# A change to a kernel

A Trainium2 kernel in raw Bass. Each change is traced through the code before it is run; then its result is given, and at the end why.

## The inputs

From the reference program:

~~~python
kernel_name = 'mk_adaln_d1_jaxref_r4_3fd88b'
_drawn_inputs = setup_inputs
def setup_inputs(seed: int=0):
    np.random.seed(seed)
    _w = jnp.asarray
    def _L0_attn_setup():
        import jax, jax.numpy as jnp
        import numpy as np
        D_MODEL = 256
        NHEAD = 16
        D_K = D_MODEL // NHEAD
        MAX_REL = 256
        key = jax.random.key(seed)
        ks = jax.random.split(key, 6)
        B, S = (4, 512)
        s = 1.0 / np.sqrt(D_MODEL)
        x = jax.random.normal(ks[0], (B, S, D_MODEL), dtype=jnp.float32)
        W_qkv = jax.random.normal(ks[1], (D_MODEL, 3 * D_MODEL), dtype=jnp.float32) * s
        b_qkv = jnp.zeros((3 * D_MODEL,), dtype=jnp.float32)
        W_out = jax.random.normal(ks[2], (D_MODEL, D_MODEL), dtype=jnp.float32) * s
        b_out = jnp.zeros((D_MODEL,), dtype=jnp.float32)
        rel_bias = jax.random.normal(ks[3], (2 * MAX_REL + 1, NHEAD), dtype=jnp.float32) * 0.02
        return {'x': x, 'W_qkv': W_qkv, 'b_qkv': b_qkv, 'W_out': W_out, 'b_out': b_out, 'rel_bias': rel_bias}
    _L0_attn_in = _L0_attn_setup()
    def _L0_ffn_setup():
        import jax, jax.numpy as jnp
        import numpy as np
        B, S, H, E, K, I = (4, 512, 256, 8, 2, 1024)
        GATE_EPS = 1e-06
        LN_EPS = 1e-05
        key = jax.random.key(seed)
        k0, k1, k2, k3 = jax.random.split(key, 4)
        x = jax.random.normal(k0, (B, S, H), jnp.float32)
        gate_w = jax.random.normal(k1, (E, H), jnp.float32) * np.float32(np.sqrt(2.0 / (H + E)))
        expert_bias = jnp.zeros((E,), jnp.float32)
        w_up = jax.random.normal(k2, (E, I, H), jnp.float32) * np.float32(np.sqrt(2.0 / (H + I)))
        w_down = jax.random.normal(k3, (E, H, I), jnp.float32) * np.float32(np.sqrt(2.0 / (H + I)))
        return {'x': x, 'gate_w': gate_w, 'expert_bias': expert_bias, 'w_up': w_up, 'w_down': w_down}
    _L0_ffn_in = _L0_ffn_setup()
    _L0_c = _w((lambda *s: np.random.randn(*s).astype(np.float32) * 0.05)(8, 256))
    _L0_wmod = _w((lambda *s: np.random.randn(*s).astype(np.float32) * 0.05)(256, 6 * 256) * 256 ** (-0.5))
    _d = {'L0_attn_x': _L0_attn_in['x'], 'L0_attn_W_qkv': _L0_attn_in['W_qkv'], 'L0_attn_b_qkv': _L0_attn_in['b_qkv'], 'L0_attn_W_out': _L0_attn_in['W_out'], 'L0_attn_b_out': _L0_attn_in['b_out'], 'L0_attn_rel_bias': _L0_attn_in['rel_bias'], 'L0_ffn_gate_w': _L0_ffn_in['gate_w'], 'L0_ffn_expert_bias': _L0_ffn_in['expert_bias'], 'L0_ffn_w_up': _L0_ffn_in['w_up'], 'L0_ffn_w_down': _L0_ffn_in['w_down'], 'L0_c': _L0_c, 'L0_wmod': _L0_wmod}
    _x0 = _d['L0_attn_x']
    _d['L0_attn_x'] = jax.random.normal(jax.random.fold_in(jax.random.key(seed), 1), (8, 512, 256), dtype=_x0.dtype)
    del _x0
    return _d
def setup_inputs(seed=0):
    import zlib
    import numpy as np
    out = dict(_drawn_inputs(seed))
    spreads = {'L0_attn_b_qkv': (0.0, 0.1), 'L0_attn_b_out': (0.0, 0.1), 'L0_ffn_expert_bias': (0.0, 0.1)}
    factors = {'L0_attn_rel_bias': 62.397}
    for name, (base, spread) in spreads.items():
        noise = np.random.default_rng([zlib.crc32(name.encode()), seed]).standard_normal(out[name].shape)
        drawn = base * np.exp(spread * noise) if base else spread * noise
        out[name] = jnp.asarray(drawn.astype(out[name].dtype))
    for name, factor in factors.items():
        out[name] = (out[name] * factor).astype(out[name].dtype)
    return out
~~~

## The kernel

This version passes the check below. Parts that the changes do not touch are left out, as marked.

~~~python
from contextlib import ExitStack
import numpy as np
import concourse.bass as bass
from concourse import mybir
F32 = mybir.dt.float32
BF16 = mybir.dt.bfloat16
I32 = mybir.dt.int32
U32 = mybir.dt.uint32
ALU = mybir.AluOpType
ACT = mybir.ActivationFunctionType
AX = mybir.AxisListType
P = 128
B, S, D = 8, 512, 256
NH, DK = 16, 16
MAXREL = 256
NE, NI = 8, 1024
LN_EPS = 1e-5
GATE_EPS = 1e-6
TB = S // P
DC = D // P
NT = B * TB
# ... lines 22 to 33 left out
def at_least(engine, semaphore, value):
    if not isinstance(value, int) or value > 0:
        engine.wait_ge(semaphore, value)
def apart(engine, passed):
    engine.sem_inc(passed, 1)
def make_identity(pool, ident, zeroed, done):
    pool.memset(ident[:, :], 0.0).then_inc(zeroed, 1)
    pool.wait_ge(zeroed, 1)
# ... lines 42 to 48 stand in the diff
        def sb(name, shape, dt=F32):
            return ctx.enter_context(nc.sbuf_tensor("s_" + name, shape, dt))
        def sem(name):
            return ctx.enter_context(nc.semaphore("s_" + name))
        self.flip = sb("flip", [P, P])
        self.v = sb("v", [P, TB, NH, 2 * DK])
        self.v_next = sb("v_next", [P, TB, D])
        self.qf = sb("qf", [P, 2, S])
        self.rest = sb("rest", [P, S])
        self.parts = sb("parts", [P, 2, PARTS, S], BF16)
        self.qs = sb("qs", [KS, 2, HALF, S], BF16)
        self.ks = sb("ks", [KS, 2, HALF, S], BF16)
        self.split_step, self.split_done, self.v_moved = sem("split_step"), sem("split_done"), sem("v_moved")
        self.parts_out = [sem("parts_out0"), sem("parts_out1")]
        self.stack_in = [sem("stack_in0"), sem("stack_in1")]
        self.h1 = sb("h1", [P, DC, S])
        self.wqkv = sb("wqkv", [P, DC, 3 * D])
        self.wo = sb("wo", [P, DC, D])
        self.gate = sb("gate", [P, DC, NE])
# ... lines 68 to 75 stand in the diff
                         allow_slow_non_contiguous=True).then_inc(self.bq_in, 16)
    def store_parts(self, engine, splits, b, k, k_done):
        of, half = (0 if FOR_NEXT[k][0] == "q" else 1), int(FOR_NEXT[k][1])
        engine.wait_ge(self.split_done, k_done)
# ... lines 80 to 105 left out
def prepare(nc, ahead, x, c_t, wmod, rel_rev, w_qkv, b_qkv, w_out, b_out, gate_t, expert_bias, mod_rows, ext_rows, splits, h1t):
    with ExitStack() as ctx:
        def sb(name, shape, dt=F32):
            return ctx.enter_context(nc.sbuf_tensor("a_" + name, shape, dt))
        def sem(name):
            return ctx.enter_context(nc.semaphore("a_" + name))
        ident, flip, v = ahead.ident, ahead.flip, ahead.v
# ... lines 113 to 117 left out
        rows = sb("rows", [B, 6 * D])
# ... lines 119 to 123 left out
        stats = sb("stats", [P, NT, 6])
        mv = sb("mv", [P, NT, 2])
        rstd = sb("rstd", [P, NT])
        less = sb("less", [P, NT])
        ht = sb("ht", [P, 2, DC, S])
        ps_mod = ctx.enter_context(nc.psum_tensor("a_ps_mod", [P, 512], F32))
        ps_col = ctx.enter_context(nc.psum_tensor("a_ps_col", [P, 512], F32))
        ps_t = ctx.enter_context(nc.psum_tensor("a_ps_t", [P, 2, DC, S], F32))
        ps_q = ctx.enter_context(nc.psum_tensor("a_ps_q", [P, 2, S], F32))
# ... lines 133 to 139 left out
        stats_done, mv_done, rstd_done, less_done, xh_done = (
            sem("stats_done"), sem("mv_done"), sem("rstd_done"), sem("less_done"), sem("xh_done"))
# ... lines 142 to 152 left out
            def load_x(b):
                sp.dma_start(xt[:, b * TB:(b + 1) * TB, :], x[b, :, :].rearrange("(t p) d -> p t d", p=P)).then_inc(x_in[b], 16)
# ... lines 155 to 256 left out
            def moments(b):
                tiles = range(b * TB, (b + 1) * TB)
                dve.wait_ge(x_in[b], 16)
                for t in tiles:
                    dve.bn_stats(stats[:, t, :], xt[:, t, :]).then_inc(stats_done, 1)
                for t in tiles:
                    dve.wait_ge(stats_done, t + 1)
                    dve.bn_aggr(mv[:, t, :], stats[:, t, :]).then_inc(mv_done, 1)
# ... lines 265 to 411 left out
FROM_BEFORE = ("back3", "turn0", "turn1", "out0", "out1", "rows0", "rows1", "logits")
def attention(nc, ahead, logits, x, h1t, mod_rows, ext_rows, splits, w_up_t, w_down_t, w_parts, rest_rows, h2_rows, sums):
    GROUPS = NH // TB
    BY_POOL = TB // 2
    with ExitStack() as ctx:
        def sb(name, shape, dt=F32):
            return ctx.enter_context(nc.sbuf_tensor("b_" + name, shape, dt))
        def sem(name):
            return ctx.enter_context(nc.semaphore("b_" + name))
        ident, flip, qf, rest, parts, qs, ks, v_next, v = (
# ... lines 422 to 425 left out
        ot = sb("ot", [P, S])
        inv = sb("inv", [P, TB, TB])
        on = sb("on", [P, TB, D])
        ont = sb("ont", [P, DC, S])
        xb = sb("xb", [P, TB, D])
        ga = sb("ga", [P, D])
        gab = sb("gab", [P, D])
        gated = sb("gated", [P, TB, D])
        mod2 = sb("mod2", [P, 3 * D])
        stats = sb("stats", [P, TB, 6])
        mv = sb("mv", [P, TB, 2])
        rstd = sb("rstd", [P, TB])
# ... lines 438 to 440 left out
        ps_s = ctx.enter_context(nc.psum_tensor("b_ps_s", [P, 2, S], F32))
        ps_t = ctx.enter_context(nc.psum_tensor("b_ps_t", [P, TB, S], F32))
        ps_o = ctx.enter_context(nc.psum_tensor("b_ps_o", [P, S], F32))
        ps_m = ctx.enter_context(nc.psum_tensor("b_ps_m", [P, S], F32))
        power_set = sem("power_set")
        dve_passed, pool_passed, sp_passed = sem("dve_passed"), sem("pool_passed"), sem("sp_passed")
        x_in = sem("x_in")
        h1, wqkv, wo, gate, b_v, b_o = ahead.h1, ahead.wqkv, ahead.wo, ahead.gate, ahead.b_v, ahead.b_o
        h1_in, w_in, gate_in = ahead.h1_in, ahead.w_in, ahead.gate_in
        parts_out, stack_in = ahead.parts_out, ahead.stack_in
        scored, biased, lower_pool, lower_act = sem("scored"), sem("biased"), sem("lower_pool"), sem("lower_act")
        turned, exped, weighed = sem("turned"), sem("exped"), sem("weighed")
        ot_out, used, freed = sem("ot_out"), sem("used"), sem("freed")
        w_piece_in = [sem("w_piece_in0"), sem("w_piece_in1")]
        stats_done, mv_done, eps_added, rstd_done, centred, h2_done, h2_out = (
            sem("stats_done"), sem("mv_done"), sem("eps_added"), sem("rstd_done"), sem("centred"), sem("h2_done"), sem("h2_out"))
        w_high, w_low, w_stored = sem("w_high"), sem("w_low"), sem("w_stored")
        split_step, split_done, inv_done = ahead.split_step, ahead.split_done, sem("inv_done")
        v_moved = ahead.v_moved
        gab_done, xg_done, gated_done, x1_done, rest_out = (
            sem("gab_done"), sem("xg_done"), sem("gated_done"), sem("x1_done"), sem("rest_out"))
        h2_scaled, rest_done, zeros_set, sums_zeroed = sem("h2_scaled"), sem("rest_done"), sem("zeros_set"), sem("sums_zeroed")
        def uses_of(kind):
            return [(n, u) for n, u in USES
                    if not (kind == "first" and u in FROM_BEFORE) and not (kind == "last" and u in FOR_NEXT)]
        def uses_before(b, kind):
# ... lines 467 to 474 stand in the diff
        block = ctx.enter_context(nc.Block())
        @block.sync
        def _(sp):
            def load_x(b, at):
                at_least(sp, used, at)
                apart(sp, sp_passed)
                at_least(sp, h2_out, b * 16)
                apart(sp, sp_passed)
                at_least(sp, rest_done, b * 2)
                apart(sp, sp_passed)
                sp.dma_start(xb[:, :, :], x[bass.ds(b, 1), :, :].rearrange("b (t p) d -> p (b t) d", p=P)).then_inc(x_in, 16)
                sp.dma_start(ga[:, :], mod_rows[bass.ds(b, 1), 2 * D:3 * D].to_broadcast([P, D])).then_inc(x_in, 16)
                sp.dma_start(mod2[:, :], mod_rows[bass.ds(b, 1), 3 * D:6 * D].to_broadcast([P, 3 * D])).then_inc(x_in, 16)
            def store_h2(b):
                sp.wait_ge(h2_done, (b + 1) * TB)
                apart(sp, sp_passed)
                sp.dma_start(h2_rows[bass.ds(b * S, S), :].rearrange("(t p) d -> p t d", p=P), xb[:, :, :]).then_inc(h2_out, 16)
            def store_rest(b):
                sp.wait_ge(rest_done, b * 2 + 2)
                apart(sp, sp_passed)
                sp.dma_start(rest_rows[bass.ds(b, 1), :, :].rearrange("b (t p) d -> p (b t) d", p=P),
                             gated[:, :, :]).then_inc(rest_out, 16)
            def zero_sums():
                sp.wait_ge(zeros_set, 1)
                for i in range(B):
                    sp.dma_start(sums[i * S:(i + 1) * S, :].rearrange("(p t) d -> p t d", p=P), gated[:, :, :]).then_inc(sums_zeroed, 16)
                sp.dma_start(sums[B * S:, :].rearrange("(p t) d -> p t d", p=P), gated[:, 0:TT, :]).then_inc(sums_zeroed, 16)
# ... lines 502 to 508 left out
                        sp.dma_start(w_raw[:, i, :].rearrange("p (c n) -> p c n", n=D),
                                     w_down_t[bass.ds(b, 1), i * NI // 2:(i + 1) * NI // 2, :].rearrange("e (c p) n -> p (e c) n", p=P)
                                     ).then_inc(w_piece_in[i], 16)
            def store_pieces(b, k):
                sp.wait_ge(w_low, b * 4 + 2 * k + 2)
# ... lines 514 to 519 stand in the diff
                if kind == "first":
                    sp.wait_ge(h1_in, 16)
                    for group in range(2, GROUPS):
                        ahead.load(sp, ext_rows, group)
                load_pieces(b, 0)
                if kind != "last":
                    for k in range(2):
# ... lines 527 to 532 stand in the diff
                    ahead.load_stack(sp, splits, b + 1, 0)
                if kind == "first":
                    zero_sums()
                if kind != "last":
# ... lines 537 to 541 left out
                if kind != "last":
                    sp.wait_ge(scored, (b + 1) * NH * TB)
                    apart(sp, sp_passed)
                    ahead.load_stack(sp, splits, b + 1, 1)
# ... lines 546 to 552 stand in the diff
            sp.wait_ge(rest_out, 16 * B)
            sp.wait_ge(sums_zeroed, 16 * (B + 1))
            sp.wait_ge(w_stored, 16 * 4 * NE)
        @block.gpsimd
        def _(pool):
            def load_h1(b, at):
                at_least(pool, used, at)
                pool.dma_start(h1[:, :, :], h1t[bass.ds(b, 1), :, :, :].rearrange("b p c s -> (b p) c s")).then_inc(h1_in, 16)
            def move_v(b, half, reads):
                pool.wait_ge(freed, reads)
                at_least(pool, weighed, (b - 1) * NH + (half + 1) * HALF)
                apart(pool, pool_passed)
                pool.tensor_copy(v[:, :, half * HALF:(half + 1) * HALF, 0:DK],
                                 v_next[:, :, half * P:(half + 1) * P].rearrange("p t (h d) -> p t h d", d=DK)).then_inc(v_moved, 1)
# ... lines 567 to 589 left out
            def residual(b, j):
                if j == 0:
                    pool.wait_ge(x_in, b * 48 + 48)
                    at_least(pool, xg_done, b * 2)
                    pool.tensor_tensor(gab[:, :], ga[:, :], b_o[:, :], ALU.mult).then_inc(gab_done, 1)
                    pool.wait_ge(gab_done, b + 1)
                pool.tensor_tensor(xb[:, 2 * j:2 * j + 2, :], xb[:, 2 * j:2 * j + 2, :],
                                   gab[:, :].unsqueeze(1).to_broadcast([P, 2, D]), ALU.add).then_inc(xg_done, 1)
            def add_x(b, j):
                pool.wait_ge(gated_done, b * 2 + j + 1)
# ... lines 600 to 612 stand in the diff
                pool.tensor_tensor(gated[:, 2 * j:2 * j + 2, :], gated[:, 2 * j:2 * j + 2, :], by_gate, ALU.add).then_inc(rest_done, 1)
            def deviation(b):
                pool.wait_ge(mv_done, (b + 1) * TB)
                at_least(pool, h2_done, b * TB)
                apart(pool, pool_passed)
                pool.tensor_scalar(rstd[:, :], mv[:, :, 1], LN_EPS, None, ALU.add).then_inc(eps_added, 1)
                pool.wait_ge(eps_added, b + 1)
                pool.tensor_tensor(rstd[:, :], rstd[:, :], power[:, :], ALU.pow).then_inc(rstd_done, 1)
# ... lines 621 to 628 left out
            def beside(b, n, kind):
                first, last = kind == "first", kind == "last"
# ... lines 631 to 656 left out
                if n == 7 and not first:
                    add_x(b - 1, 0)
                if n == 9 and not first:
                    add_x(b - 1, 1)
                if n == 9.5 and not last:
                    split_high(2, (b + 1) * 4 + 2, use(b, kind, "q1") + 1)
                if n == 10 and not last:
                    split_low(2, (b + 1) * 4 + 2)
                if n == 10.5 and not last:
# ... lines 666 to 671 stand in the diff
                    piece_high(b, 2)
                if n == 12.5:
                    piece_high(b, 3)
                if n == 13.5:
# ... lines 676 to 682 left out
                if n == 15.5 and not last:
                    move_v(b + 1, 0, use(b, kind, "v1") + 1)
            def batch(b, kind):
                for n in range(NH):
                    beside(b, n, kind)
                    lower(b, n, 0)
# ... lines 689 to 698 stand in the diff
        @block.scalar
        def _(act):
            def project_out(name, done, at):
                act.wait_ge(used, at + 1)
                at_least(act, split_done, done - 1)
                ahead.project_out(act, name, ps_m[:, :]).then_inc(freed, 1)
            def lower(b, n, t):
                act.wait_ge(biased, (b * NH + n) * TB + t + 1)
                act.activation(sn[:, n % 2, t, :], sn[:, n % 2, t, :], ACT.Identity, bias=mn[:, n % 2, t:t + 1], scale=-1.0
                               ).then_inc(lower_act, 1)
            def exp(h, m, pair):
                act.wait_ge(turned, h * 2 + pair + 1)
                at_least(act, weighed, h - 1)
                act.activation(pt[:, m, 2 * pair:2 * pair + 2, :], ps_t[:, 2 * pair:2 * pair + 2, :], ACT.Exp).then_inc(exped, 1)
            def turn_out(c, at):
                act.wait_ge(used, at + 1)
                act.activation(ont[:, c, :], ps_m[:, :], ACT.Copy).then_inc(freed, 1)
            def outputs(g, at):
                act.wait_ge(weighed, g * TB + TB)
                at_least(act, used, at)
                act.activation(ot[:, :], ps_o[:, :], ACT.Copy).then_inc(ot_out, 1)
# ... lines 720 to 725 left out
            def batch(b, kind):
                for n in range(NH):
# ... lines 728 to 732 left out
                    if n in (10, 14):
                        g = (n - 6) // TB
                        outputs(b * GROUPS + g, use(b, kind, f"back{g - 1}") + 1)
# ... lines 736 to 739 left out
                        lower(b, n, t)
                    read_shared(b, n + 0.5, kind)
                    if kind != "first" or n > 0:
                        exp(h - 1, (n + 1) % 2, 1)
# ... lines 744 to 753 stand in the diff
                k = (b * NH + n) * TB + t
                dve.wait_ge(scored, k + 1)
                at_least(dve, turned, (b * NH + n - 1) * 2)
                apart(dve, dve_passed)
                at = (TB - 1 - t) * P
                dve.tensor_tensor_reduce(sn[:, n % 2, t, :], ps_s[:, t % 2, :], ahead.tile[:, n, at:at + S], -1.0, BIG, ALU.add, ALU.min,
                                         mn[:, n % 2, t:t + 1]).then_inc(biased, 1)
            def values(b, j, at):
                dve.wait_ge(used, at + 1)
                at_least(dve, v_moved, b * 2)
                dve.tensor_tensor(v_next[:, 2 * j:2 * j + 2, :], ps_m[:, :].rearrange("p (t n) -> p t n", n=D),
                                  b_v[:, :].unsqueeze(1).to_broadcast([P, 2, D]), ALU.add).then_inc(freed, 1)
            def back(b, g, at):
                dve.wait_ge(used, at + 1)
                turned_back = ps_m[:, :].rearrange("p (h t w) -> p h t w", h=TB, t=TB)
                dve.reciprocal(inv[:, :, :], turned_back[:, :, :, DK]).then_inc(inv_done, 1)
                dve.wait_ge(inv_done, b * GROUPS + g + 1)
                dve.tensor_tensor(on[:, :, g * TB * DK:(g + 1) * TB * DK].rearrange("p t (h d) -> p h t d", d=DK),
                                  turned_back[:, :, :, 0:DK], inv[:, :, :].unsqueeze(3).to_broadcast([P, TB, TB, DK]),
                                  ALU.mult).then_inc(freed, 1)
            def gate_out(b, j, at):
                dve.wait_ge(used, at + 1)
                dve.wait_ge(x_in, b * 48 + 48)
                at_least(dve, rest_out, b * 16)
                dve.wait_ge(sums_zeroed, 16 * (B + 1))
                dve.tensor_tensor(gated[:, 2 * j:2 * j + 2, :], ps_m[:, :].rearrange("p (t n) -> p t n", n=D),
                                  ga[:, :].unsqueeze(1).to_broadcast([P, 2, D]), ALU.mult).then_inc(freed, 1)
                dve.wait_ge(freed, at + 1)
                dve.sem_inc(gated_done, 1)
            def moments(b, ts):
                dve.wait_ge(x1_done, b * 2 + 2)
                for t in ts:
                    dve.bn_stats(stats[:, t, :], gated[:, t, :]).then_inc(stats_done, 1)
            def collect(b):
                at_least(dve, rstd_done, b)
                dve.wait_ge(stats_done, (b + 1) * TB)
                apart(dve, dve_passed)
                for t in range(TB):
                    dve.bn_aggr(mv[:, t, :], stats[:, t, :]).then_inc(mv_done, 1)
# ... lines 793 to 807 stand in the diff
                dve.tensor_copy(logits[:, bass.ds(b * TB, TB), :],
                                ps_m[:, 0:TB * NE].rearrange("p (t e) -> p t e", e=NE)).then_inc(freed, 1)
            def between(b, n, kind):
                for m, u in uses_of(kind):
                    if m == n and u == "back3":
                        back(b - 1, 3, use(b, kind, u))
                    elif m == n and u[:4] == "back":
                        back(b, int(u[4]), use(b, kind, u))
# ... lines 816 to 839 left out
            def batch(b, kind):
                for n in range(NH):
                    if kind == "first" and n % TB == 0:
                        dve.wait_ge(ahead.loaded[n // TB], 16 * TB)
                    add_bias(b, n, 0)
                    add_bias(b, n, 1)
                    between(b, n, kind)
                    add_bias(b, n, 2)
# ... lines 848 to 861 stand in the diff
                k = (b * NH + n) * TB + t
                at_least(pe, biased, k - 1)
                half, m = n // HALF, n % HALF
                pe.matmul(ps_s[:, t % 2, :], qs[:, half, m, t * P:(t + 1) * P], ks[:, half, m, :],
                          start=True, stop=True).then_inc(scored, 1)
            def turn_scores(h, m, pair):
                at_least(pe, exped, (h - 1) * 2 + pair + 1)
                for t in range(TB):
# ... lines 870 to 874 left out
                    for j in (2 * pair, 2 * pair + 1):
                        mm = pe.transpose(ps_t[:, j, t * P:(t + 1) * P], sn[:, m, t, j * P:(j + 1) * P], ident[:, :])
                mm.then_inc(turned, 1)
            def weigh(b, n):
# ... lines 879 to 884 left out
                for j in range(TB):
                    for t in range(TB):
                        mm = pe.matmul(ps_o[2 * DK * t:2 * DK * (t + 1), n % TB * P:(n % TB + 1) * P], v[:, j, n, :],
                                       pt[:, n % 2, j, t * P:(t + 1) * P], start=(j == 0), stop=(j == TB - 1))
                mm.then_inc(weighed, 1)
            def project(b, name, at):
                at_least(pe, freed, at)
                pe.wait_ge(h1_in, b * 16)
                if name[0] == "v":
                    for t in range(2):
                        for c in range(DC):
                            j = 2 * int(name[1]) + t
                            mm = pe.matmul(ps_m[:, t * D:(t + 1) * D], h1[:, c, j * P:(j + 1) * P], wqkv[:, c, 2 * D:3 * D],
                                           start=(c == 0), stop=(c == DC - 1))
                else:
                    col = ("q0", "q1", "k0", "k1").index(name) * P
                    for c in range(DC):
                        mm = pe.matmul(ps_m[:, :], wqkv[:, c, col:col + P], h1[:, c, :], start=(c == 0), stop=(c == DC - 1))
                mm.then_inc(used, 1)
            def back(g, at):
                pe.wait_ge(ot_out, g + 1)
                at_least(pe, freed, at)
                for i in range(TB):
                    mm = pe.transpose(ps_m[:, i * P:(i + 1) * P], ot[:, i * P:(i + 1) * P], ident[:, :])
                mm.then_inc(used, 1)
            def turn_outputs(c, at):
                at_least(pe, freed, at)
                for t in range(TB):
                    mm = pe.transpose(ps_m[:, t * P:(t + 1) * P], on[:, t, c * P:(c + 1) * P], flip[:, :])
                mm.then_inc(used, 1)
            def project_outputs(j, at):
                at_least(pe, freed, at)
                for t in range(2):
                    for c in range(DC):
                        mm = pe.matmul(ps_m[:, t * D:(t + 1) * D], ont[:, c, (2 * j + t) * P:(2 * j + t + 1) * P], wo[:, c, :],
                                       start=(c == 0), stop=(c == DC - 1))
                mm.then_inc(used, 1)
            def turn_rows(b, c, at):
                pe.wait_ge(h2_done, (b + 1) * TB)
                at_least(pe, freed, at)
                for t in range(TB):
                    mm = pe.transpose(ps_m[:, t * P:(t + 1) * P], xb[:, t, c * P:(c + 1) * P], ident[:, :])
                mm.then_inc(used, 1)
            def route_rows(at):
                at_least(pe, freed, at)
                for t in range(TB):
                    for c in range(DC):
                        mm = pe.matmul(ps_m[:, t * NE:(t + 1) * NE], ont[:, c, t * P:(t + 1) * P], gate[:, c, :],
                                       start=(c == 0), stop=(c == DC - 1))
                mm.then_inc(used, 1)
# ... lines 935 to 955 left out
            def batch(b, kind):
                for n in range(NH):
# ... lines 958 to 971 left out
                    elif kind != "first":
                        weigh(b - 1, n + NH - 2)
                    shared(b, n + 0.5, kind)
            by_batches(batch)
            for pair in range(2):
# ... lines 977 to 990 stand in the diff
STEPS = B * S // ROWS
RUN_TILES = MAX_TILES
LAST = RUN_TILES - 1
assert RUN_TILES % 2 == 1
TABLE = RUN_TILES + 2
SPARE = 2
SLOT, LOADED = range(2)
def load_weights(engine, kept, w_parts, e):
    for k, w in enumerate((kept.wu, kept.wd)):
        engine.dma_start(w[:, e % 2, :, :, :].rearrange("p s c n -> p s (c n)"),
                         w_parts[e, k, :, :, :].rearrange("s p n -> p s n")).then_inc(kept.w_ready[e % 2], 16)
class Kept:
    def __init__(self, nc, ctx):
        def sb(name, shape, dt=F32):
            return ctx.enter_context(nc.sbuf_tensor("k_" + name, shape, dt))
        self.rest = sb("rest", [P, NT, D])
        self.gb = sb("gb", [P, B, D])
        self.w_ready = [ctx.enter_context(nc.semaphore(f"k_w_ready{slot}")) for slot in range(2)]
        self.gates = sb("gates", [P, 2, NT])
        self.rows = sb("rows", [P, 2, NT], U32)
        self.tokens = sb("tokens", [P, TABLE * TT], U32)
        self.places = sb("places", [P, TABLE, 2, TT], U32)
        self.scattered = sb("scattered", [P, 1], I32)
        self.tiles = sb("tiles", [P, 2, TABLE], I32)
        self.filled = sb("filled", [P, NE], I32)
        self.xg = sb("xg", [P, 2, TT, D])
        self.x_in = [ctx.enter_context(nc.semaphore(f"k_x_in{slot}")) for slot in range(2)]
        self.wu = sb("wu", [P, 2, PIECES, DC, NI], BF16)
        self.wd = sb("wd", [P, 2, PIECES, NIC, D], BF16)
def route(nc, kept, logits, rest_rows, mod_rows, e_bias, w_parts, gate_rows, h2_rows):
    FILLS = TABLE * TT
    AT_ONCE = 8
    with ExitStack() as ctx:
        def sb(name, shape, dt=F32):
            return ctx.enter_context(nc.sbuf_tensor("c_" + name, shape, dt))
        def sem(name):
            return ctx.enter_context(nc.semaphore("c_" + name))
        before = sb("before", [P, P], BF16)
# ... lines 1029 to 1039 left out
        both = sb("both", [P, NT, NE], BF16)
# ... lines 1041 to 1050 left out
        index = sb("index", [P, TABLE])
# ... lines 1052 to 1059 left out
        GROUPS = 2 * NT // AT_ONCE
# ... lines 1061 to 1068 left out
        ps_f = ctx.enter_context(nc.psum_tensor("c_ps_f", [P, 512], F32))
        ps_r = ctx.enter_context(nc.psum_tensor("c_ps_r", [P, 2, NT, 2 * NE], F32))
# ... lines 1071 to 1234 left out
def experts(nc, kept, ident, w_parts, h2_rows, gate_rows, sums, out):
    BANKS = 4
    with ExitStack() as ctx:
        def sb(name, shape, dt=F32):
            return ctx.enter_context(nc.sbuf_tensor("d_" + name, shape, dt))
        def sem(name):
            return ctx.enter_context(nc.semaphore("d_" + name))
# ... lines 1242 to 1249 left out
        ps_x = ctx.enter_context(nc.psum_tensor("d_ps_x", [P, 2, DC * ROWS], F32))
        ps_u = ctx.enter_context(nc.psum_tensor("d_ps_u", [P, BANKS, 512], F32))
        ps_y = ctx.enter_context(nc.psum_tensor("d_ps_y", [P, TT, 512], F32))
        y = sb("y", [P, NT, D])
        stats = sb("stats", [P, NT, 6])
        mv = sb("mv", [P, NT, 2])
        rstd = sb("rstd", [P, NT])
# ... lines 1257 to 1260 left out
        x_high, g_high, tokens_set, places_set, pool_passed = (
            sem("x_high"), sem("g_high"), sem("tokens_set"), sem("places_set"), sem("pool_passed"))
        y_out = sem("y_out")
        y_in = [sem(f"y_in{b}") for b in range(B)]
        power_set, stats_done, mv_done, eps_added, rstd_done = (
            sem("power_set"), sem("stats_done"), sem("mv_done"), sem("eps_added"), sem("rstd_done"))
# ... lines 1267 to 1399 left out
            def moments(b):
                dve.wait_ge(y_in[b], 16)
                for t in range(b * TB, (b + 1) * TB):
                    dve.bn_stats(stats[:, t, :], y[:, t, :]).then_inc(stats_done, 1)
                for t in range(b * TB, (b + 1) * TB):
                    dve.wait_ge(stats_done, t + 1)
                    dve.bn_aggr(mv[:, t, :], stats[:, t, :]).then_inc(mv_done, 1)
# ... lines 1407 to 1427 left out
        def _(pe):
# ... lines 1429 to 1436 left out
            def up(t, u, slot, loaded):
                pe.wait_ge(kept.w_ready[slot], loaded)
                for j in range(NIC):
                    n = 0
                    for c in range(DC):
                        for w, x in PRODUCTS:
                            mm = pe.matmul(ps_u[:, j // 2, j % 2 * ROWS:(j % 2 + 1) * ROWS], kept.wu[:, slot, w, c, j * P:(j + 1) * P],
# ... lines 1444 to 1447 left out
            def down(t, u, slot):
                at_least(pe, y_ready, t * TT)
                for j in range(NIC):
                    if j % 2 == 0:
                        pe.wait_ge(g_split, t * BANKS + j // 2 + 1)
                    for i in range(TT):
                        for n, (w, x) in enumerate(PRODUCTS):
                            mm = pe.matmul(ps_y[:, i, 0:D], gp[:, u, x, j * ROWS + i * P:j * ROWS + (i + 1) * P],
# ... lines 1456 to 1477 left out
def adaln_block(nc, x, w_qkv, b_qkv, w_out, b_out, rel_rev, gate_t, expert_bias, w_up_t, w_down_t, c_t, wmod, out):
    def scratch(name, shape, dt=F32):
        return nc.dram_tensor(name, shape, dt, kind="Internal").ap()
    mod_rows = scratch("mod_rows", (B, 6 * D))
    ext_rows = scratch("ext_rows", (NH, EXT))
    h1t = scratch("h1t", (B, P, DC, S))
    splits = scratch("splits", (B, 2, 2, PARTS, P, S), BF16)
    rest_rows = scratch("rest_rows", (B, S, D))
    w_parts = scratch("w_parts", (NE, 2, PIECES, P, WN), BF16)
    h2_rows = scratch("h2_rows", (B * S, D))
    gate_rows = scratch("gate_rows", (2 * B * S, 1))
    sums = scratch("sums", (B * S + ROWS, D))
    with ExitStack() as ctx:
# ... lines 1491 to 1498 stand in the diff
        kept = Kept(nc, ctx)
        route(nc, kept, logits, rest_rows, mod_rows, e_bias, w_parts, gate_rows, h2_rows)
        experts(nc, kept, ident, w_parts, h2_rows, gate_rows, sums, out)
def kernel(**inputs):
# ... lines 1503 to 1530 left out
~~~

## The check

Each version is built for the chip and then run in the instruction-level simulator with its race detector on. The run must end, and the outputs must be finite and agree with the reference within bounds. A version can fail by a data race, a semaphore race, a deadlock, NaN or inf, wrong values, a read of memory that it has not written, or a refusal by the build. The simulator fills memory that was never written with NaN and refuses most reads of bytes that still belong to an earlier tile.

## Change 1, to the kernel above

~~~diff
--- before.py
+++ after.py
@@ -42,7 +42,7 @@
     pool.affine_select(out=ident[:, :], in_=ident[:, :], compare_op=ALU.not_equal, fill=1.0, base=0,
                        pattern=[[-1, P]], channel_multiplier=1).then_inc(done, 1)
 class Ahead:
-    def __init__(self, nc, ctx, ident, e_bias):
+    def __init__(self, nc, ctx, ident, e_bias, h1_in):
         self.ident, self.e_bias = ident, e_bias
         self.tile = ctx.enter_context(nc.sbuf_tensor("s_tile", [P, NH, ZW], F32))
         self.loaded = [ctx.enter_context(nc.semaphore(f"s_loaded{g}")) for g in range(NH // TB)]
@@ -68,8 +68,8 @@
         self.b_col = sb("b_col", [P, 4])
         self.b_v = sb("b_v", [P, D])
         self.b_o = sb("b_o", [P, D])
-        self.h1_in, self.w_in, self.const_in, self.bq_in, self.gate_in = (
-            sem("h1_in"), sem("w_in"), sem("const_in"), sem("bq_in"), sem("gate_in"))
+        self.h1_in = h1_in
+        self.w_in, self.const_in, self.bq_in, self.gate_in = sem("w_in"), sem("const_in"), sem("bq_in"), sem("gate_in")
     def load_projections(self, engine, w_qkv, b_qkv):
         engine.dma_start(self.wqkv[:, :, :], w_qkv.rearrange("(c p) n -> p c n", p=P)).then_inc(self.w_in, 16)
         engine.dma_start(self.b_col[:, :], b_qkv[0:2 * D].rearrange("(c p) -> p c", p=P),
@@ -467,8 +467,19 @@
             return 0 if kind == "first" else len(uses_of("first")) + (b - 1) * len(USES)
         def use(b, kind, name):
             return uses_before(b, kind) + [u for _, u in uses_of(kind)].index(name)
-        def end_use(name):
-            return uses_before(B - 1, "last") + len(uses_of("last")) + FROM_BEFORE.index(name)
+        ALL_USES = uses_before(B - 1, "last") + len(uses_of("last"))
+        x_last, mod_last = v_next, h1[:, :, :].rearrange("p c s -> p (c s)")[:, 0:3 * D]
+        last_in, last_gated, pe_end, act_end, dve_end = (
+            sem("last_in"), sem("last_gated"), sem("pe_end"), sem("act_end"), sem("dve_end"))
+        PE_ENDS = ("turn0", "back", "turn1a", "turn1b", "out0", "out1", "out2", "out3",
+                   "rows00", "rows01", "rows10", "rows11", "logits")
+        DVE_ENDS = ("ont0", "on", "ont1b", "rows0", "rows1")
+        def by_pe(name):
+            return PE_ENDS.index(name) + 1
+        def by_dve(name):
+            return DVE_ENDS.index(name) + 1
+        def row_bank(j, c):
+            return (ps_s[:, c, 0:S // 2], ps_t[:, c, S // 2:])[j]
         def by_batches(batch):
             for b in range(B):
                 batch(b, "first" if b == 0 else "last" if b == B - 1 else "middle")
@@ -514,6 +525,14 @@
                 for i in range(2):
                     sp.dma_start(w_parts[bass.ds(b, 1), k, :, :, i * WC:(i + 1) * WC].rearrange("e s p n -> p (e s) n"),
                                  w_split[:, i, :, :]).then_inc(w_stored, 16)
+            def load_last():
+                sp.wait_ge(v_moved, B * 2)
+                sp.wait_ge(used, uses_before(B - 1, "last"))
+                sp.dma_start(x_last[:, :, :], x[B - 1, :, :].rearrange("(t p) d -> p t d", p=P)).then_inc(last_in, 16)
+                sp.dma_start(mod_last, mod_rows[B - 1:B, 3 * D:6 * D].to_broadcast([P, 3 * D])).then_inc(last_in, 16)
+                sp.wait_ge(freed, use(B - 1, "last", "out1") + 1)
+                sp.wait_ge(gab_done, B - 1)
+                sp.dma_start(ga[:, :], mod_rows[B - 1:B, 2 * D:3 * D].to_broadcast([P, D])).then_inc(last_in, 16)
             def batch(b, kind):
                 if kind != "first":
                     load_x(b - 1, uses_before(b, kind) - 1)
@@ -527,6 +546,8 @@
                         ahead.store_parts(sp, splits, b + 1, k, (b + 1) * 4 + k + 1)
                 store_pieces(b, 0)
                 load_pieces(b, 1)
+                if kind == "last":
+                    load_last()
                 if kind != "last":
                     sp.wait_ge(scored, (b * NH + HALF) * TB)
                     apart(sp, sp_passed)
@@ -546,7 +567,6 @@
                 if kind != "first":
                     store_rest(b - 1)
             by_batches(batch)
-            load_x(B - 1, uses_before(B - 1, "last") + len(uses_of("last")))
             store_h2(B - 1)
             store_rest(B - 1)
             sp.wait_ge(h2_out, 16 * B)
@@ -600,13 +620,24 @@
                 pool.wait_ge(xg_done, b * 2 + 2)
                 pool.tensor_tensor(gated[:, 2 * j:2 * j + 2, :], gated[:, 2 * j:2 * j + 2, :], xb[:, 2 * j:2 * j + 2, :],
                                    ALU.add).then_inc(x1_done, 1)
+            def gate_last():
+                pool.wait_ge(last_in, 48)
+                pool.tensor_tensor(wo[:, :, :], wo[:, :, :], ga[:, :].unsqueeze(1).to_broadcast([P, DC, D]), ALU.mult).then_inc(last_gated, 1)
+                pool.wait_ge(xg_done, (B - 1) * 2)
+                pool.tensor_tensor(gab[:, :], ga[:, :], b_o[:, :], ALU.mult).then_inc(last_gated, 1)
+            def residual_last(j):
+                pool.wait_ge(last_gated, 2)
+                apart(pool, pool_passed)
+                pool.tensor_tensor(x_last[:, 2 * j:2 * j + 2, :], x_last[:, 2 * j:2 * j + 2, :],
+                                   gab[:, :].unsqueeze(1).to_broadcast([P, 2, D]), ALU.add).then_inc(xg_done, 1)
             def rest_of(b, j):
                 if j == 0:
                     pool.wait_ge(h2_done, (b + 1) * TB)
                 by_gate = rest[:, :].rearrange("p (t d) -> p t d", d=D)
                 at_least(pool, rest_done, b * 2 + j)
                 apart(pool, pool_passed)
-                pool.tensor_tensor(by_gate, xb[:, 2 * j:2 * j + 2, :], mod2[:, 2 * D:3 * D].unsqueeze(1).to_broadcast([P, 2, D]),
+                mod = mod_last if b == B - 1 else mod2
+                pool.tensor_tensor(by_gate, xb[:, 2 * j:2 * j + 2, :], mod[:, 2 * D:3 * D].unsqueeze(1).to_broadcast([P, 2, D]),
                                    ALU.mult).then_inc(h2_scaled, 1)
                 pool.wait_ge(h2_scaled, b * 2 + j + 1)
                 apart(pool, pool_passed)
@@ -666,6 +697,10 @@
                     split_high(3, (b + 1) * 4 + 3, use(b, kind, "k1") + 1)
                 if n == 11 and not last:
                     split_low(3, (b + 1) * 4 + 3)
+                if n == 10 and last:
+                    gate_last()
+                if n in (10.5, 11) and last:
+                    residual_last(int(n - 10))
                 if n == 11.5 and not first:
                     deviation(b - 1)
                 if n == 12:
@@ -689,10 +724,6 @@
                     lower(b, n, 1)
                     beside(b, n + 0.5, kind)
             by_batches(batch)
-            for j in range(2):
-                residual(B - 1, j)
-            for j in range(2):
-                add_x(B - 1, j)
             deviation(B - 1)
             for j in range(2):
                 rest_of(B - 1, j)
@@ -744,10 +775,15 @@
             by_batches(batch)
             for pair in range(2):
                 exp(B * NH - 1, 1, pair)
-            outputs(B * GROUPS - 1, uses_before(B - 1, "last") + len(uses_of("last")))
-            for name in ("turn", "rows"):
-                for c in range(DC):
-                    turn_out(c, end_use(f"{name}{c}"))
+            act.wait_ge(weighed, B * NH)
+            act.wait_ge(used, ALL_USES)
+            act.activation(ot[:, :], ps_o[:, :], ACT.Copy).then_inc(ot_out, 1)
+            act.wait_ge(pe_end, by_pe("turn1a"))
+            act.activation(ont[:, 1, 0:S // 2], ps_s[:, 1, 0:S // 2], ACT.Copy).then_inc(act_end, 1)
+            for j in range(2):
+                at = slice(j * S // 2, (j + 1) * S // 2)
+                act.wait_ge(pe_end, by_pe(f"rows{j}0"))
+                act.activation(ont[:, 0, at], row_bank(j, 0), ACT.Copy).then_inc(act_end, 1)
         @block.vector
         def _(dve):
             def add_bias(b, n, t):
@@ -793,15 +829,17 @@
             def centre(b, ts):
                 dve.wait_ge(mv_done, (b + 1) * TB)
                 apart(dve, dve_passed)
+                mod = mod_last if b == B - 1 else mod2
                 for t in ts:
-                    dve.scalar_tensor_tensor(out=xb[:, t, :], in0=gated[:, t, :], scalar=mv[:, t, 0:1], in1=mod2[:, D:2 * D],
+                    dve.scalar_tensor_tensor(out=xb[:, t, :], in0=gated[:, t, :], scalar=mv[:, t, 0:1], in1=mod[:, D:2 * D],
                                              op0=ALU.subtract, op1=ALU.mult).then_inc(centred, 1)
             def normal(b, ts):
                 dve.wait_ge(rstd_done, b + 1)
                 dve.wait_ge(centred, (b + 1) * TB)
                 apart(dve, dve_passed)
+                mod = mod_last if b == B - 1 else mod2
                 for t in ts:
-                    dve.scalar_tensor_tensor(out=xb[:, t, :], in0=xb[:, t, :], scalar=rstd[:, t:t + 1], in1=mod2[:, 0:D],
+                    dve.scalar_tensor_tensor(out=xb[:, t, :], in0=xb[:, t, :], scalar=rstd[:, t:t + 1], in1=mod[:, 0:D],
                                              op0=ALU.mult, op1=ALU.add).then_inc(h2_done, 1)
             def keep_logits(b, at):
                 dve.wait_ge(used, at + 1)
@@ -848,14 +886,34 @@
                     add_bias(b, n, 3)
                     between(b, n + 0.5, kind)
             by_batches(batch)
-            back(B - 1, 3, end_use("back3"))
-            for j in range(2):
-                gate_out(B - 1, j, end_use(f"out{j}"))
-            moments(B - 1, range(TB))
+            dve.wait_ge(pe_end, by_pe("turn0"))
+            dve.tensor_copy(ont[:, 0, :], ps_s[:, 0, :]).then_inc(dve_end, 1)
+            dve.wait_ge(pe_end, by_pe("back"))
+            by_head = ps_m[:, :].rearrange("p (h t w) -> p h t w", h=TB, t=TB)
+            dve.reciprocal(inv[:, :, :], by_head[:, :, :, DK]).then_inc(inv_done, 1)
+            dve.wait_ge(inv_done, B * GROUPS)
+            dve.tensor_tensor(on[:, :, 3 * TB * DK:].rearrange("p t (h d) -> p h t d", d=DK), by_head[:, :, :, 0:DK],
+                              inv[:, :, :].unsqueeze(3).to_broadcast([P, TB, TB, DK]), ALU.mult).then_inc(dve_end, 1)
+            dve.wait_ge(pe_end, by_pe("turn1b"))
+            dve.tensor_copy(ont[:, 1, S // 2:], ps_o[:, 0:S // 2]).then_inc(dve_end, 1)
+            dve.wait_ge(xg_done, B * 2)
+            dve.wait_ge(rest_out, (B - 1) * 16)
+            for t in range(TB):
+                dve.wait_ge(pe_end, by_pe(f"out{t}"))
+                dve.tensor_tensor(gated[:, t, :], ps_t[:, t, 0:D], x_last[:, t, :], ALU.add).then_inc(x1_done, 1)
+                dve.wait_ge(x1_done, (B - 1) * 2 + t + 1)
+                dve.bn_stats(stats[:, t, :], gated[:, t, :]).then_inc(stats_done, 1)
             collect(B - 1)
+            dve.wait_ge(h2_out, (B - 1) * 16)
+            dve.wait_ge(rest_done, (B - 1) * 2)
             centre(B - 1, range(TB))
             normal(B - 1, range(TB))
-            keep_logits(B - 1, end_use("logits"))
+            for j in range(2):
+                at = slice(j * S // 2, (j + 1) * S // 2)
+                dve.wait_ge(pe_end, by_pe(f"rows{j}1"))
+                dve.tensor_copy(ont[:, 1, at], row_bank(j, 1)).then_inc(dve_end, 1)
+            dve.wait_ge(pe_end, by_pe("logits"))
+            dve.tensor_copy(logits[:, (B - 1) * TB:, :], ps_m[:, 0:TB * NE].rearrange("p (t e) -> p t e", e=NE))
         @block.tensor
         def _(pe):
             def score(b, n, t):
@@ -977,14 +1035,43 @@
                 turn_scores(B * NH - 1, 1, pair)
             weigh(B - 1, NH - 2)
             weigh(B - 1, NH - 1)
-            back(B * GROUPS - 1, end_use("back3"))
-            for c in range(DC):
-                turn_outputs(c, end_use(f"turn{c}"))
+            def turn_on(c, ts, bank):
+                for i, t in enumerate(ts):
+                    mm = pe.transpose(bank[:, i * P:(i + 1) * P], on[:, t, c * P:(c + 1) * P], flip[:, :])
+                mm.then_inc(pe_end, 1)
+            pe.wait_ge(freed, ALL_USES)
+            turn_on(0, range(TB), ps_s[:, 0, :])
+            pe.wait_ge(ot_out, B * GROUPS)
+            for i in range(TB):
+                mm = pe.transpose(ps_m[:, i * P:(i + 1) * P], ot[:, i * P:(i + 1) * P], ident[:, :])
+            mm.then_inc(pe_end, 1)
+            pe.wait_ge(dve_end, by_dve("ont0"))
+            pe.wait_ge(last_gated, 1)
+            for t in range(2):
+                pe.matmul(ps_t[:, t, 0:D], ont[:, 0, t * P:(t + 1) * P], wo[:, 0, :], start=True, stop=False)
+            pe.wait_ge(dve_end, by_dve("on"))
+            turn_on(1, (0, 1), ps_s[:, 1, :])
+            turn_on(1, (2, 3), ps_o)
+            for t in range(2, TB):
+                pe.matmul(ps_t[:, t, 0:D], ont[:, 0, t * P:(t + 1) * P], wo[:, 0, :], start=True, stop=False)
+            pe.wait_ge(act_end, 1)
+            pe.wait_ge(dve_end, by_dve("ont1b"))
+            for t in range(TB):
+                pe.matmul(ps_t[:, t, 0:D], ont[:, 1, t * P:(t + 1) * P], wo[:, 1, :], start=False, stop=True).then_inc(pe_end, 1)
             for j in range(2):
-                project_outputs(j, end_use(f"out{j}"))
-            for c in range(DC):
-                turn_rows(B - 1, c, end_use(f"rows{c}"))
-            route_rows(end_use("logits"))
+                pe.wait_ge(h2_done, (B - 1) * TB + 2 * j + 2)
+                for c in range(DC):
+                    for i in range(2):
+                        mm = pe.transpose(row_bank(j, c)[:, i * P:(i + 1) * P], xb[:, 2 * j + i, c * P:(c + 1) * P], ident[:, :])
+                    mm.then_inc(pe_end, 1)
+            for j in range(2):
+                pe.wait_ge(act_end, j + 2)
+                pe.wait_ge(dve_end, by_dve(f"rows{j}"))
+                for t in (2 * j, 2 * j + 1):
+                    for c in range(DC):
+                        mm = pe.matmul(ps_m[:, t * NE:(t + 1) * NE], ont[:, c, t * P:(t + 1) * P], gate[:, c, :],
+                                       start=(c == 0), stop=(c == DC - 1))
+            mm.then_inc(pe_end, 1)
 TT = 2
 ROWS = TT * P
 MAX_TILES = 2 * B * S // ROWS + NE - 1
@@ -1491,8 +1578,9 @@
         logits = ctx.enter_context(nc.sbuf_tensor("logits", [P, NT, NE], F32))
         ident = ctx.enter_context(nc.sbuf_tensor("ident", [P, P], F32))
         e_bias = ctx.enter_context(nc.sbuf_tensor("e_bias", [P, NE], F32))
+        h1_in = ctx.enter_context(nc.semaphore("h1_in"))
         with ExitStack() as ctx_ahead:
-            ahead = Ahead(nc, ctx_ahead, ident, e_bias)
+            ahead = Ahead(nc, ctx_ahead, ident, e_bias, h1_in)
             prepare(nc, ahead, x, c_t, wmod, rel_rev, w_qkv, b_qkv, w_out, b_out, gate_t, expert_bias, mod_rows, ext_rows, splits, h1t)
             attention(nc, ahead, logits, x, h1t, mod_rows, ext_rows, splits,
                       w_up_t, w_down_t, w_parts, rest_rows, h2_rows, sums)
~~~

### Trace

1. Hunks in order.
 - `Ahead.__init__`: `h1_in` comes in as an argument; the other four semaphores keep their names.
 - Attention head: `end_use` goes; `ALL_USES`, `x_last = v_next`, `mod_last` (768 of 1024 columns of `h1`), five semaphores, the end-name tables and `row_bank` (`ps_s`, `ps_t`) come.
 - SP: `load_last` in the last batch; the trailing `load_x(B - 1)` goes.
 - Pool: `gate_last`, `residual_last`, `mod` in `rest_of`; the trailing `residual` and `add_x` go.
 - ACT, DVE, PE: new tails over `ps_s`, `ps_t`, `ps_o`, `ps_m`, `ont`, `on`, `gated`.
 - `adaln_block`: `h1_in` allocated in the outer context.

2. `h1_in`. The name loses its "s_" prefix; the other prefixes printed are a_, b_, c_, d_, k_, so no printed name collides. Waits such as `pe.wait_ge(h1_in, b * 16)` reach the same object. It only lives longer.

3. `load_last`, overwriting `h1`. Is any reader left? `project` is the printed reader in attention, and the last kind leaves out `FOR_NEXT` uses. `sp.wait_ge(used, uses_before(B - 1, "last"))` covers every use of batches 0 to 6, and each projection waited for its `h1_in` load first. Old load, reads, new load form one chain.

4. `load_last`, overwriting `v_next`. `sp.wait_ge(v_moved, B * 2)` needs 16 increments. Printed `move_v(b + 1, ...)` runs for batches 1 to 7, giving 14 if both halves are moved. Does a deadlock follow? `v_moved` lives in `Ahead`, beside `split_done`, whose numbering `(b + 1) * 4 + k` already counts batch 0 in `prepare`. `prepare` also takes `v`. `project` is written for the batch whose rows it makes (`h1_in` at b * 16); `values(b)` with that numbering waits `b * 2`, which for b = 1 requires two increments before any `move_v`. This fits two increments from `prepare`. The deciding lines are left out, so a shortage is not shown.

5. `ga`. Its readers for batch 6 are `gate_out` and the first product of `residual`. SP waits for `freed` at `out1` + 1 and `gab_done` at 7, both of which follow those reads. `out1` of batch 6 waits `rest_out` at 96, stored in batch 6, so it does not depend on the stores that SP issues after `load_last`.

6. Can Pool and SP block each other? Pool at n = 10 waits `last_in` 48. SP must have passed `store_pieces(7, 0)`, which waits `w_low` 30, and `load_pieces(7, 1)`. Pieces 2 and 3 begin at n = 12 and 12.5; pieces 0 and 1 sit in unprinted lines ahead of the n = 7 entry. `add_x(6, 1)` at n = 9 already needs `gated_done`, which comes with `out1`, so Pool itself has passed that point. No cycle appears in what is printed.

7. `gate_last`. `wo[:, :, :]` times `ga` broadcast over DC scales output columns, which equals multiplying the product by `ga` afterwards. Batch 6's projections have read `wo`: `last_in` follows `freed` at `out1` + 1. `gab` is rewritten after `xg_done` 14, so `residual(6)` is done. PE waits `last_gated` 1: could the second increment satisfy it first? Each Q7 core takes its share of instruction N before N+1, as the Trainium skill's GPSIMD page has it, and an instruction completes only when all eight cores are done. The second completion implies the first.

8. `residual_last` at 10.5 and 11 gives j = 0 and 1, bringing `xg_done` to 16. The operands are fp32 in SBUF, legal on Pool. x + ga·b_o lands in `x_last`, and DVE waits `xg_done` 16 before reading it. That same chain carries `last_in`, so `mod_last` is visible to DVE.

9. PE tail counts. Increments: turn0 1, back 2, turn1a 3, turn1b 4, out0 to out3 5 to 8, rows00 9, rows01 10, rows10 11, rows11 12, logits 13. `PE_ENDS` has the same thirteen in that order. DVE: ont0 1, on 2, ont1b 3, rows0 4, rows1 5, matching `DVE_ENDS`. ACT: 1, then 2 and 3, matching `act_end` 1 and `j + 2`.

10. Banks at 512 fp32 each: `ps_s` two, `ps_t` four, `ps_o` and `ps_m` one each.
 - `turn_on(0)` writes `ps_s` bank 0. The last scores there were read by `add_bias`; `lower` waits `biased`, and `turn_scores` consumes the lowered `sn`, though its wait lines are left out.
 - `on` columns 0:128 are heads 0 to 7, from back0 and back1; `freed` at `ALL_USES` covers them. The DVE write to 192:256 is disjoint.
 - `ps_m` is rewritten after `freed` `ALL_USES`. ACT writes `ot` after `used` `ALL_USES`, and PE reads it after `ot_out` 32.
 - `ps_o` receives tiles 2 and 3 after that same wait, so ACT's copy from it is over.
 - `ps_t` is taken after the final `weigh`, which consumes the last `pt`; its wait lines are left out too.

11. Accumulation. Four `start=True, stop=False` groups stay open at once. Is a first-matmul clear able to hit another? The clear covers one 2 KiB bank, by the Trainium skill's PSUM page; `ps_t[:, t, 0:D]` puts each t in its own bank, and the transposes between go to `ps_s` and `ps_o`. The groups survive. The c = 1 halves wait `act_end` 1 and ont1b.

12. Concurrent bank use. DVE reads `ps_t` bank t while PE writes bank t + 1: distinct banks. Rows: rows00 and rows01 go to `ps_s` banks 0 and 1, rows10 and rows11 to upper halves of `ps_t` banks 0 and 1. ACT reads bank c = 0 and DVE bank c = 1, each after its transposes. Their earlier readers ended before `h2_done` or before PE's waits on ont0 and `act_end` 1. `ps_m` for logits is free after the wait on "on".

13. `ont` reuse. ACT rewrites `ont[:, 0, ...]` after rows00, when PE's output matmuls have finished; DVE rewrites chunk 1 after rows01. Logits for j = 0 read columns 0:256 while 256:512 are written, which is disjoint.

14. DVE middle. `gated` is written after `rest_out` 112. `x1_done` stood at 14 (waited in `moments(6)`), and the waits are 15 to 18. `stats_done` reaches 32, the value in `collect(7)`. Removing `load_x(7)` removed its guards on `xb`; `h2_out` 112 and `rest_done` 14 are restated before `centre`. Batch 6's PE reads of `xb` precede `keep_logits(6)` on DVE, and `add_x(6)` precedes `x1_done` 14. `inv` is reused after PE's `freed` `ALL_USES`, through back. PSUM is only ever one input of each DVE operation.

15. Endings. `deviation(7)` gets `mv_done` 32; `rest_of(7)` uses `mod_last`; SP's stores get `h2_done` 32 and `rest_done` 16. The final `logits` copy has no increment and no printed later reader within this block; the old copy's last `freed` has no waiter in the printed lines.

16. Weighing. No printed line gives a fault. The riskiest new access is the load over `v_next` and `h1`, closed by `sp.wait_ge(v_moved, B * 2)` and `sp.wait_ge(used, uses_before(B - 1, "last"))`; the remaining doubt is the unprinted `v_moved` count, a hang if it stops at 14. The forecast is that the version passes.

Verdict before the run: it passes the check (chance of passing: 82 in 100).

### Result

The version passed the check. It also gave the right result on a Trainium2 chip.

## Why change 1 passed

A near version failed with a data race:

~~~text
PsumBankConflict: PSUM bank conflict (core 0): DVE READ(b_ps_o) and the earlier Activation READ(b_ps_o) both use PSUM bank 6, partitions 0-31, and nothing orders them: the earlier instruction is Activation instruction #648 and engine DVE is only synchronized with Activation instructions through #647.
Prior Instruction I-4258 : ACT Activation wait:S[b_used]>=122 out=[dt.float32@b_ot_set:[[512, 128], [1, 256]]] in=[dt.float32@b_ps_o_set:[[512, 128], [1, 256]], 0, 1, 0] func=ActivationFunctionType.Copy  update:S[b_ot_half]++1
[cut]
~~~

From that version to this one (the hunks that bear on the fault; 4 others are left out):

~~~diff
--- before.py
+++ after.py
@@ -470,8 +470,15 @@
         ALL_USES = uses_before(B - 1, "last") + len(uses_of("last"))
         x_last, mod_last = v_next, h1[:, :, :].rearrange("p c s -> p (c s)")[:, 0:3 * D]
-        last_in, b_gated, wo_gated = sem("last_in"), sem("b_gated"), sem("wo_gated")
-        ot_half, turned_on, turned_back, on_set, ont_set, out_done, rows_turned, rows_set, logits_done = (
-            sem("ot_half"), sem("turned_on"), sem("turned_back"), sem("on_set"), sem("ont_set"), sem("out_done"),
-            sem("rows_turned"), sem("rows_set"), sem("logits_done"))
+        last_in, last_gated, pe_end, act_end, dve_end = (
+            sem("last_in"), sem("last_gated"), sem("pe_end"), sem("act_end"), sem("dve_end"))
+        PE_ENDS = ("turn0", "back", "turn1a", "turn1b", "out0", "out1", "out2", "out3",
+                   "rows00", "rows01", "rows10", "rows11", "logits")
+        DVE_ENDS = ("ont0", "on", "ont1b", "rows0", "rows1")
+        def by_pe(name):
+            return PE_ENDS.index(name) + 1
+        def by_dve(name):
+            return DVE_ENDS.index(name) + 1
+        def row_bank(j, c):
+            return (ps_s[:, c, 0:S // 2], ps_t[:, c, S // 2:])[j]
         def by_batches(batch):
             for b in range(B):
@@ -771,11 +778,11 @@
             act.wait_ge(weighed, B * NH)
             act.wait_ge(used, ALL_USES)
-            act.activation(ot[:, 0:S // 2], ps_o[:, 0:S // 2], ACT.Copy).then_inc(ot_half, 1)
-            act.wait_ge(turned_on, 2)
-            act.activation(ont[:, 1, 0:S // 2], ps_s[:, 1, 0:S // 2], ACT.Copy).then_inc(ont_set, 1)
+            act.activation(ot[:, :], ps_o[:, :], ACT.Copy).then_inc(ot_out, 1)
+            act.wait_ge(pe_end, by_pe("turn1a"))
+            act.activation(ont[:, 1, 0:S // 2], ps_s[:, 1, 0:S // 2], ACT.Copy).then_inc(act_end, 1)
             for j in range(2):
                 at = slice(j * S // 2, (j + 1) * S // 2)
-                act.wait_ge(rows_turned, j + 1)
-                act.activation(ont[:, 0, at], ps_s[:, 0, at], ACT.Copy).then_inc(rows_set, 1)
+                act.wait_ge(pe_end, by_pe(f"rows{j}0"))
+                act.activation(ont[:, 0, at], row_bank(j, 0), ACT.Copy).then_inc(act_end, 1)
         @block.vector
         def _(dve):
@@ -880,21 +887,18 @@
                     between(b, n + 0.5, kind)
             by_batches(batch)
-            dve.wait_ge(weighed, B * NH)
-            dve.wait_ge(used, ALL_USES)
-            dve.tensor_copy(ot[:, S // 2:], ps_o[:, S // 2:]).then_inc(ot_half, 1)
-            dve.wait_ge(turned_on, 1)
-            dve.tensor_copy(ont[:, 0, :], ps_s[:, 0, :]).then_inc(ont_set, 1)
-            dve.wait_ge(turned_back, 1)
+            dve.wait_ge(pe_end, by_pe("turn0"))
+            dve.tensor_copy(ont[:, 0, :], ps_s[:, 0, :]).then_inc(dve_end, 1)
+            dve.wait_ge(pe_end, by_pe("back"))
             by_head = ps_m[:, :].rearrange("p (h t w) -> p h t w", h=TB, t=TB)
             dve.reciprocal(inv[:, :, :], by_head[:, :, :, DK]).then_inc(inv_done, 1)
             dve.wait_ge(inv_done, B * GROUPS)
             dve.tensor_tensor(on[:, :, 3 * TB * DK:].rearrange("p t (h d) -> p h t d", d=DK), by_head[:, :, :, 0:DK],
-                              inv[:, :, :].unsqueeze(3).to_broadcast([P, TB, TB, DK]), ALU.mult).then_inc(on_set, 1)
-            dve.wait_ge(turned_on, 2)
-            dve.tensor_copy(ont[:, 1, S // 2:], ps_s[:, 1, S // 2:]).then_inc(ont_set, 1)
+                              inv[:, :, :].unsqueeze(3).to_broadcast([P, TB, TB, DK]), ALU.mult).then_inc(dve_end, 1)
+            dve.wait_ge(pe_end, by_pe("turn1b"))
+            dve.tensor_copy(ont[:, 1, S // 2:], ps_o[:, 0:S // 2]).then_inc(dve_end, 1)
             dve.wait_ge(xg_done, B * 2)
             dve.wait_ge(rest_out, (B - 1) * 16)
             for t in range(TB):
-                dve.wait_ge(out_done, t + 1)
+                dve.wait_ge(pe_end, by_pe(f"out{t}"))
                 dve.tensor_tensor(gated[:, t, :], ps_t[:, t, 0:D], x_last[:, t, :], ALU.add).then_inc(x1_done, 1)
                 dve.wait_ge(x1_done, (B - 1) * 2 + t + 1)
@@ -907,7 +911,7 @@
             for j in range(2):
                 at = slice(j * S // 2, (j + 1) * S // 2)
-                dve.wait_ge(rows_turned, j + 1)
-                dve.tensor_copy(ont[:, 1, at], ps_s[:, 1, at]).then_inc(rows_set, 1)
-            dve.wait_ge(logits_done, 1)
+                dve.wait_ge(pe_end, by_pe(f"rows{j}1"))
+                dve.tensor_copy(ont[:, 1, at], row_bank(j, 1)).then_inc(dve_end, 1)
+            dve.wait_ge(pe_end, by_pe("logits"))
             dve.tensor_copy(logits[:, (B - 1) * TB:, :], ps_m[:, 0:TB * NE].rearrange("p (t e) -> p t e", e=NE))
         @block.tensor
@@ -1032,38 +1036,41 @@
             weigh(B - 1, NH - 2)
             weigh(B - 1, NH - 1)
-            def turn_on(c):
-                for t in range(TB):
-                    mm = pe.transpose(ps_s[:, c, t * P:(t + 1) * P], on[:, t, c * P:(c + 1) * P], flip[:, :])
-                mm.then_inc(turned_on, 1)
+            def turn_on(c, ts, bank):
+                for i, t in enumerate(ts):
+                    mm = pe.transpose(bank[:, i * P:(i + 1) * P], on[:, t, c * P:(c + 1) * P], flip[:, :])
+                mm.then_inc(pe_end, 1)
             pe.wait_ge(freed, ALL_USES)
-            turn_on(0)
-            pe.wait_ge(ot_half, 2)
+            turn_on(0, range(TB), ps_s[:, 0, :])
+            pe.wait_ge(ot_out, B * GROUPS)
             for i in range(TB):
                 mm = pe.transpose(ps_m[:, i * P:(i + 1) * P], ot[:, i * P:(i + 1) * P], ident[:, :])
-            mm.then_inc(turned_back, 1)
-            pe.wait_ge(ont_set, 1)
-            pe.wait_ge(wo_gated, 1)
+            mm.then_inc(pe_end, 1)
+            pe.wait_ge(dve_end, by_dve("ont0"))
+            pe.wait_ge(last_gated, 1)
             for t in range(2):
                 pe.matmul(ps_t[:, t, 0:D], ont[:, 0, t * P:(t + 1) * P], wo[:, 0, :], start=True, stop=False)
-            pe.wait_ge(on_set, 1)
-            turn_on(1)
+            pe.wait_ge(dve_end, by_dve("on"))
+            turn_on(1, (0, 1), ps_s[:, 1, :])
+            turn_on(1, (2, 3), ps_o)
             for t in range(2, TB):
                 pe.matmul(ps_t[:, t, 0:D], ont[:, 0, t * P:(t + 1) * P], wo[:, 0, :], start=True, stop=False)
-            pe.wait_ge(ont_set, 3)
+            pe.wait_ge(act_end, 1)
+            pe.wait_ge(dve_end, by_dve("ont1b"))
             for t in range(TB):
-                pe.matmul(ps_t[:, t, 0:D], ont[:, 1, t * P:(t + 1) * P], wo[:, 1, :], start=False, stop=True).then_inc(out_done, 1)
+                pe.matmul(ps_t[:, t, 0:D], ont[:, 1, t * P:(t + 1) * P], wo[:, 1, :], start=False, stop=True).then_inc(pe_end, 1)
             for j in range(2):
                 pe.wait_ge(h2_done, (B - 1) * TB + 2 * j + 2)
                 for c in range(DC):
-                    for t in (2 * j, 2 * j + 1):
-                        mm = pe.transpose(ps_s[:, c, t * P:(t + 1) * P], xb[:, t, c * P:(c + 1) * P], ident[:, :])
-                mm.then_inc(rows_turned, 1)
+                    for i in range(2):
+                        mm = pe.transpose(row_bank(j, c)[:, i * P:(i + 1) * P], xb[:, 2 * j + i, c * P:(c + 1) * P], ident[:, :])
+                    mm.then_inc(pe_end, 1)
             for j in range(2):
-                pe.wait_ge(rows_set, 2 * j + 2)
+                pe.wait_ge(act_end, j + 2)
+                pe.wait_ge(dve_end, by_dve(f"rows{j}"))
                 for t in (2 * j, 2 * j + 1):
                     for c in range(DC):
                         mm = pe.matmul(ps_m[:, t * NE:(t + 1) * NE], ont[:, c, t * P:(t + 1) * P], gate[:, c, :],
                                        start=(c == 0), stop=(c == DC - 1))
-            mm.then_inc(logits_done, 1)
+            mm.then_inc(pe_end, 1)
 TT = 2
 ROWS = TT * P
~~~

The easiest place to break was the final evacuation of `ps_o`. In the near version ACT and DVE each copied half of it after the same `weighed` and `used` waits. The message pins ACT's half (256 columns, `b_ot_half`) as the earlier read. The only DVE read of `ps_o` among the near version's printed lines is `dve.tensor_copy(ot[:, S // 2:], ps_o[:, S // 2:])`. The columns are disjoint but both lie in bank 6, and nothing orders the two reads. The Trainium skill's PSUM page states the rule: two engines on one bank and quadrant collide, even read against read, at any columns.

This version has ACT alone run `act.activation(ot[:, :], ps_o[:, :], ACT.Copy).then_inc(ot_out, 1)`. PE reuses `ps_o` only after `pe.wait_ge(ot_out, B * GROUPS)`, and DVE reads it only after `dve.wait_ge(pe_end, by_pe("turn1b"))`. That is a chain ACT, PE, DVE.

The diff separates shared banks in two more places. The halves of chunk 1 go to `ps_s` bank 1 for ACT and `ps_o` for DVE. `row_bank` puts the second row half in `ps_t`, so PE does not write a bank that ACT or DVE may still read. Whether those two spots would have failed in the near version is not run.

The trace in hindsight. Step 10 came nearest: the `ot_out` 32 wait (8 batches of 4 groups) orders ACT's copy from `ps_o` before PE's transposes into it. No step names the other link, DVE's wait for turn1b before it reads `ps_o`. Step 12 adds that rows00 and rows01 use `ps_s` banks 0 and 1, and rows10 and rows11 use `ps_t` banks 0 and 1. The recounts hold: 13 PE increments, `last_in` 48, `xg_done` 16, `x1_done` 15 to 18.

Step 4 guessed that `prepare` supplies two `v_moved` increments beyond the 14 it counted from `move_v`, whose second-half calls are not printed; the pass shows that 16 is reached. Step 6 guessed that pieces 0 and 1 sit in unprinted lines; the run ended, so no cycle exists there. Step 10 left wait lines unseen, and step 15 did not name what orders the last `logits` copy; the check reported no race there.

To carry over. When a change splits a PSUM evacuation between ScalarE and VectorE, or lets PE refill part of a tile still being read, check the bank and quadrant rather than the columns: each pair of engines on one bank and quadrant needs a semaphore chain, or separate banks or quadrants.
